# A change to a kernel

A Trainium2 kernel in raw Bass. Each change is traced through the code before it is run; then its result is given, and at the end why.

## The inputs

From the reference program:

~~~python
kernel_name = 'mk_metaformer_d1_conv_nchw256_r2_adef15'
~~~

The reference program's inputs, by name, type and shape:

~~~text
x: float32 [16, 128, 32, 32]
L0_conv_W_qkv: float32 [384, 128]
L0_conv_W_out: float32 [128, 128]
L0_conv_b_out: float32 [128]
L0_conv_g_norm: float32 [128]
L0_conv_g_out: float32 [128]
L0_ffn_gate_w: float32 [128, 8]
L0_ffn_gate_b: float32 [8]
L0_ffn_W1: float32 [8, 128, 256]
L0_ffn_b1: float32 [8, 256]
L0_ffn_W2: float32 [8, 256, 128]
L0_ffn_b2: float32 [8, 128]
~~~

## The kernel

This version passes the check below. Parts that the changes do not touch are left out, as marked.

~~~python
from contextlib import ExitStack
import concourse.bass as bass
from concourse import mybir
ALU = mybir.AluOpType
ACT = mybir.ActivationFunctionType
X_AXIS = mybir.AxisListType.X
F32 = mybir.dt.float32
F32R = mybir.dt.float32r
P = 128
BATCH, CH, TOK = 16, 128, 1024
TILES = TOK // P
HALF = TOK // 2
HT = HALF // P
HEADS, HEAD_DIM = 4, 32
EXPERTS, HIDDEN = 8, 256
# ... lines 16 to 40 stand in the diff
        self.index = pair * 2 + parity
    def plus(self, n):
        return Image(self.pair + (self.parity + n) // 2, (self.parity + n) % 2)
def wait(eng, sem, value):
    if not isinstance(value, int) or value > 0:
        eng.wait_ge(sem, value)
def build(nc, x, w_qkv, w_out, b_out, g_norm, g_out, gate_w, gate_b, w1, b1, w2, b2, out):
# ... lines 48 to 52 left out
    with ExitStack() as ctx:
        def sb(name, shape, dt=F32):
            return ctx.enter_context(nc.sbuf_tensor(name, shape, dt))
        def sem(name):
            return ctx.enter_context(nc.semaphore(name))
        hidden_ps = ctx.enter_context(nc.psum_tensor("hidden_ps", [P, HB, HALF], F32))
        y_ps = ctx.enter_context(nc.psum_tensor("y_ps", [P, 2, HALF], F32))
        ab = ctx.enter_context(nc.psum_tensor("ab", [P, 2, HALF], F32))
# ... lines 61 to 68 left out
        g_out_bc = sb("g_out_bc", [P, P])
        b_out_bc = sb("b_out_bc", [P, P])
        gate_b_bc = sb("gate_b_bc", [P, EXPERTS])
        gate_w_sb = sb("gate_w_sb", [P, EXPERTS])
        w_mean = sb("w_mean", [P, 3])
# ... lines 74 to 76 left out
        wqkv_h = sb("wqkv_h", [P, 3 * P], F32R)
        wqkv_l = sb("wqkv_l", [P, 3 * P], F32R)
        w_out_t = sb("w_out_t", [P, P])
        b1_t = sb("b1_t", [P, EXPERTS * KT])
# ... lines 81 to 86 left out
        xh = sb("xh", [P, TOK], F32R)
        xl = sb("xl", [P, TOK], F32R)
        x_tok = sb("x_tok", [P, 2, TILES, CH])
        bn1 = sb("bn1", [P, TILES, 6])
        st1 = sb("st1", [P, 5, TILES])
        r1 = sb("r1", [P, TILES])
        qkv = sb("qkv", [P, TILES, 3 * P])
        q_stat = sb("q_stat", [P, 3, TILES * HEADS])
        k_part = sb("k_part", [P, P])
        k_max = sb("k_max", [P, 1])
# ... lines 97 to 99 left out
        mix = sb("mix", [P, 2, P])
        q_ch = sb("q_ch", [P, 2, TOK])
        square = sb("square", [P, 2, HALF])
        ss = sb("ss", [P, 2, TILES])
        r_rms = sb("r_rms", [P, TILES])
        x1_tok = sb("x1_tok", [P, TILES, CH])
        bn2 = sb("bn2", [P, TILES, 6])
        st2 = sb("st2", [P, 6, TILES])
        r2 = sb("r2", [P, TILES])
        xf_tok = sb("xf_tok", [P, TILES, CH])
        x1_ch = sb("x1_ch", [P, 2, TOK])
        xf_ch = sb("xf_ch", [P, TOK])
        xfh = sb("xfh", [P, 2, TOK], F32R)
        xfl = sb("xfl", [P, 2, TOK], F32R)
        gate = sb("gate", [P, 6, TILES, EXPERTS])
        gate_stat = sb("gate_stat", [P, 7, TILES])
# ... lines 116 to 122 stand in the diff
        wqkv_c = cw[:, 0, 1, 0:3 * P].rearrange("p (j c) -> p j c", j=3)
        w1_raw = cw[:, 1, 0:4, :].rearrange("p a n -> p (a n)")
        w2_raw = cw[:, 1, 4:8, :].rearrange("p a n -> p (a n)")
        s_load_qkv, s_load_small, s_load_experts = sem("load_qkv"), sem("load_small"), sem("load_experts")
        s_const, s_ident = sem("const_done"), sem("ident_done")
        s_wqkv, s_wtr, s_wready = sem("wqkv_centered"), sem("weights_transposed"), sem("weights_ready")
# ... lines 129 to 131 left out
        s_x_tr = sem("x_transposed")
        s_x_tok = sem("x_tok_done")
        s_st1 = sem("stats1_step")
        s_r1 = sem("r1_done")
        s_qkv_mm, s_qkv = sem("qkv_product"), sem("qkv_scaled")
        s_q_max, s_k_part = sem("q_max"), sem("k_part_max")
        s_q_sub, s_k_sub = sem("q_shifted"), sem("k_shifted")
        s_kt_mm, s_k_max, s_kb_mm = sem("k_max_transposed"), sem("k_max_step"), sem("k_max_spread")
        s_exp = sem("exp_done")
        s_q_sum, s_q_norm = sem("q_sum_step"), sem("q_normalised")
        s_c_mm, s_ctx, s_m_mm, s_mix = sem("context"), sem("context_step"), sem("mix_product"), sem("mix_done")
        s_q_tr, s_q_ch = sem("q_transposed"), sem("q_ch_done")
        s_fin, s_square, s_ss = sem("attention_out"), sem("square_done"), sem("square_sum")
        s_rms, s_y, s_x1 = sem("rms_step"), sem("normed_out"), sem("x1_done")
        s_st2, s_r2, s_xf = sem("stats2_step"), sem("r2_done"), sem("xf_done")
        s_o_tr, s_x1_ch = sem("x1_transposed"), sem("x1_ch_done")
        s_g_tr, s_xf_ch = sem("xf_transposed"), sem("xf_ch_done")
        s_xf_split = sem("xf_split")
# ... lines 150 to 157 stand in the diff
        POOL_CONSTS = 4 + EXPERTS
        CREDIT, STORE_CREDIT = 4, 16
        READ_OUT = {"F0": (s_y, 2, 1), "F1": (s_y, 2, 2), "X0": (s_x_tok, 2, 1), "X1": (s_x_tok, 2, 2),
                    "O0": (s_x1_ch, 2, 1), "O1": (s_x1_ch, 2, 2), "G0": (s_xf_ch, 2, 1), "G1": (s_xf_ch, 2, 2),
                    "L": (s_gate, GATE, 1), "KT": (s_k_max, 2, 1), "KB": (s_k_sub, 1, 1), "W": (s_cw_rows, 1, 1),
# ... lines 163 to 178 stand in the diff
            with eng.Fori(0, BATCH // 2 - 1) as pair:
                for parity in range(2):
# ... lines 181 to 316 left out
        def _(act):
            act.dma_start(w_out_raw[:, :], w_out).then_inc(s_load_small, 16)
            act.dma_start(b1_raw[:, :], b1.rearrange("e (k p) -> (e k) p", p=P)).then_inc(s_load_small, 16)
            act.dma_start(b2_raw[:, :], b2).then_inc(s_load_small, 16)
            act.dma_start(g_out_bc[:, :], g_out.partition_broadcast(P)).then_inc(s_load_small, 16)
# ... lines 322 to 397 stand in the diff
            for i in range(HEADS):
                rows = slice(i * HEAD_DIM, (i + 1) * HEAD_DIM)
                for j in range(HEADS):
                    dve.memset(head_mask[rows, j * HEAD_DIM:(j + 1) * HEAD_DIM],
# ... lines 402 to 408 stand in the diff
            dve.tensor_tensor(wqkv_c, wqkv_raw, g_norm_bc[:, :].unsqueeze(1).broadcast_to((P, 3, P)),
                              ALU.mult).then_inc(s_wqkv, 1)
            dve.wait_ge(s_wqkv, 1)
            dve.tensor_reduce(w_mean[:, :], wqkv_c, X_AXIS, ALU.add).then_inc(s_wqkv, 1)
# ... lines 413 to 429 left out
            def split_experts():
# ... lines 431 to 435 left out
                dve.tensor_tensor(w1l[:, :, :].rearrange("p e n -> p (e n)"), w1_raw, w1f.bitcast(F32),
                                  ALU.subtract).then_inc(s_wsplit, 1)
# ... lines 438 to 445 stand in the diff
                h, e = u // EXPERTS, u % EXPERTS
# ... lines 447 to 513 stand in the diff
                    dve.wait_ge(s_st2, base + k)
                mean_e, m2_e, mean_o, m2_o = (bn2[:, :, k] for k in (1, 2, 4, 5))
                then(dve.tensor_tensor(st2[:, 0, :], mean_e, mean_o, ALU.subtract), 2)
                then(dve.tensor_tensor(st2[:, 4, :], mean_e, mean_o, ALU.add), 3)
                then(dve.tensor_tensor(st2[:, 1, :], m2_e, m2_o, ALU.add), 4)
                dve.tensor_scalar(st2[:, 5, :], st2[:, 4, :], 0.5, None, ALU.mult)
                dve.tensor_scalar(st2[:, 1, :], st2[:, 1, :], 1.0 / CH, LN_T_EPS, ALU.mult, ALU.add).then_inc(s_st2, 1)
                then(dve.scalar_tensor_tensor(out=st2[:, 2, :], in0=st2[:, 0, :], scalar=0.25, in1=st2[:, 0, :],
                                              op0=ALU.mult, op1=ALU.mult), 6)
                dve.tensor_tensor(st2[:, 3, :], st2[:, 1, :], st2[:, 2, :], ALU.add).then_inc(s_st2, 1)
            def stats1(base):
# ... lines 525 to 530 left out
                dve.tensor_scalar(st1[:, 3, :], st1[:, 1, :], 1.0 / CH, RMS_EPS * LN_C_EPS / CH, ALU.mult, ALU.add)
                then(dve.scalar_tensor_tensor(out=st1[:, 2, :], in0=st1[:, 0, :], scalar=0.25, in1=st1[:, 0, :],
# ... lines 533 to 575 stand in the diff
                    dve.wait_ge(s_x_tok, n * 2 + h + 1)
                    if h == 0:
# ... lines 578 to 603 stand in the diff
                if s == DVE_SLOT["k_max"]:
                    dve.wait_ge(s_kt_mm, n + 1)
                    dve.tensor_reduce(k_max[:, :], ab[:, BANK_OF["KT"], 0:P], X_AXIS, ALU.max).then_inc(s_k_max, 1)
                    dve.wait_ge(s_k_max, n * 2 + 1)
                    dve.tensor_scalar(k_diag[:, :], ident[:, :], k_max[:, 0:1], None, ALU.mult).then_inc(s_k_max, 1)
# ... lines 609 to 611 left out
                    dve.tensor_tensor(k, k, ab[:, BANK_OF["KB"], 0:P].unsqueeze(1).broadcast_to((P, TILES, P)),
                                      ALU.subtract).then_inc(s_k_sub, 1)
# ... lines 614 to 620 left out
                if s == DVE_SLOT["ctx"]:
                    dve.wait_ge(s_c_mm, n + 1)
                    wait(dve, s_m_mm, n)
                    wait(dve, s_mix, n)
                    dve.tensor_tensor(ctx_t[:, :], ab[:, BANK_OF["C"], 0:P], head_mask[:, :], ALU.mult).then_inc(s_ctx, 1)
# ... lines 626 to 631 stand in the diff
                                             op1=ALU.add).then_inc(s_mix, 1)
            run(dve, body)
        @block.tensor
        def _(pe):
            def parts(out_ap, lhs, rhs, start, stop):
                (lh, ll), (rh, rl) = lhs, rhs
                pe.matmul(out_ap, lh, rh, start=start, stop=False)
                pe.matmul(out_ap, ll, rh, start=False, stop=False)
                return pe.matmul(out_ap, lh, rl, start=False, stop=stop)
            def up(b, s):
# ... lines 642 to 647 stand in the diff
                      (xfh[:, b.parity, cols], xfl[:, b.parity, cols]), True, True).then_inc(s_up, 1)
            def down(b, s):
                u, e, k = s // KT, s // KT % EXPERTS, s % KT
                if k == 0:
# ... lines 652 to 660 stand in the diff
            for j in range(3):
                last = pe.transpose(ab[:, 0, j * P:(j + 1) * P], wqkv_raw[:, j, :], ident[:, :])
            last.then_inc(s_wtr, 1)
# ... lines 664 to 666 left out
            pe.transpose(ab[:, 1, P:P + n], b1_raw[:, :], ident[0:n, 0:n])
            pe.transpose(ab[:, 1, P + n:P + n + EXPERTS], b2_raw[:, :],
# ... lines 669 to 691 stand in the diff
                                                 mix[:, a2.parity, :], start=True, stop=True)
                            last.then_inc(s_fin, 1)
                        for h in [h for h in range(2) if s == PE_SLOT[f"O{h}"]]:
                            if h == 0:
# ... lines 696 to 714 stand in the diff
                        for h in [h for h in range(2) if s == PE_SLOT[f"X{h}"]]:
                            if h == 0:
                                pe.wait_ge(s_x_in[a1.parity], a1.pair * 16 + 16)
                            turn(f"X{h}", lambda k: x_sb[:, a1.parity, (h * HT + k) * P:(h * HT + k + 1) * P],
                                 s_x_tr)
# ... lines 720 to 729 stand in the diff
                        if s == PE_SLOT["KB"]:
                            pe.wait_ge(s_k_max, n * 2 + 2)
                            pe.matmul(claim("KB")[:, 0:P], ones[:, :], k_diag[:, :], start=True,
                                      stop=True).then_inc(s_kb_mm, 1)
                        if s == PE_SLOT["C"]:
                            pe.wait_ge(s_exp, n * 2 + 2)
                            bank = claim("C")
# ... lines 737 to 743 left out
                        if s == PE_SLOT["M"]:
                            pe.wait_ge(s_ctx, n * 2 + 1)
                            pe.matmul(claim("M")[:, 0:P], ctx_t[:, :], w_out_t[:, :], start=True,
                                      stop=True).then_inc(s_m_mm, 1)
                        for h in [h for h in range(2) if s == PE_SLOT[f"T{h}"]]:
# ... lines 749 to 760 stand in the diff
                        up(a2, s)
            run(pe, body)
# ... lines 763 to 783 left out
~~~

## The check

Each version is built for the chip and then run in the instruction-level simulator with its race detector on. The run must end, and the outputs must be finite and agree with the reference within bounds. A version can fail by a data race, a semaphore race, a deadlock, NaN or inf, wrong values, a read of memory that it has not written, or a refusal by the build. The simulator fills memory that was never written with NaN and refuses most reads of bytes that still belong to an earlier tile.

## Change 1, to the kernel above

~~~diff
--- before.py
+++ after.py
@@ -16,25 +16,28 @@
 KT = HIDDEN // P
 SLOTS = 2 * EXPERTS * KT
 UNITS = 2 * EXPERTS
-AHEAD = 3
+AHEAD = 4
+LOW_AHEAD = 3
 WB = 4
 HB = 4
+GB = 8
+PICKS = 2
 LN_C_EPS, LN_T_EPS, RMS_EPS = 1e-6, 1e-5, 1e-12
 PE_SLOT = {"F0": 0, "F1": 1, "X0": 7, "X1": 8, "O0": 9, "O1": 10, "G0": 12, "G1": 13, "Q0": 14, "Q1": 14,
-           "Q2": 15, "Q3": 15, "Q4": 16, "Q5": 16, "Q6": 17, "Q7": 17, "L": 18, "KT": 20, "KB": 22, "W": 25,
-           "C": 26, "T0": 27, "M": 28, "T1": 28}
+           "Q2": 15, "Q3": 15, "Q4": 16, "Q5": 16, "Q6": 17, "Q7": 17, "L": 18, "KT": 20, "KB": 22, "W": 28.5,
+           "C": 26, "M": 27, "T0": 28, "T1": 28}
 ACT_SLOT = {"square0": 1, "square1": 2, "x_tok0": 8, "x_tok1": 9, "x1_ch0": 10, "x1_ch1": 11, "xf_ch0": 13,
-            "xf_ch1": 14, "exp": 23, "cw_rows": 26, "q_ch0": 28, "q_ch1": 29}
-DVE_SLOT = {"ss0": 2, "ss1": 3, "norm0": 5, "norm1": 6, "bn2_0": 8, "bn2_1": 9, "bn1_0": 10, "xf": 11, "bn1_1": 12,
+            "xf_ch1": 14, "exp": 23, "cw_rows": 29.5, "q_ch0": 28, "q_ch1": 29}
+BANK_OF = {"F0": 0, "F1": 1, "X0": 0, "X1": 1, "O0": 0, "O1": 1, "G0": 0, "G1": 1, "Q0": 0, "Q1": 1, "Q2": 0, "Q3": 1, "Q4": 0, "Q5": 1, "Q6": 0, "Q7": 1, "L": 0, "KT": 1, "KB": 0, "W": 1, "C": 0, "M": 1, "T0": 0, "T1": 1}
+DVE_SLOT = {"ss0": 2, "ss1": 3, "norm0": 5, "norm1": 6, "bn2_0": 8, "bn2_1": 9, "stats2": 9, "bn1_0": 10, "xf0": 11, "xf1": 11, "bn1_1": 12, "stats1": 12,
             "qkv0": 14, "qkv1": 14, "qkv2": 15, "qkv3": 15, "qkv4": 16, "qkv5": 16, "qkv6": 17, "qkv7": 17,
-            "scores": 18, "q_max": 19, "k_part": 20, "k_max": 21, "k_shift": 22, "pick0": 24, "q_sum": 25,
-            "pick1": 24, "pick2": 24, "ctx": 27, "mix": 29}
+            "scores": 18, "q_max": 19, "k_part": 20, "k_max": 21, "k_shift": 22, "pick": 23.5, "q_sum": 25,
+            "ctx": 27, "mix": 29}
 POOL_SLOT = {"rms": 3, "x_high": 5, "x_low": 6, "x1": 7, "r2": 10, "r1": 12, "xf_high": 14, "xf_low": 15,
              "q_shift": 20, "q_norm": 25}
+STAGE_1 = ("X0", "X1", "Q0", "Q1", "Q2", "Q3", "Q4", "Q5", "Q6", "Q7", "KT", "KB", "C", "M", "T0", "T1")
 STAGE_2 = ("F0", "F1", "O0", "O1", "G0", "G1", "L", "W")
-BANK_USES = [(name, n % 2, 2 if name in STAGE_2 else 1) for n, name in enumerate(
-    sorted(PE_SLOT, key=lambda name: (PE_SLOT[name], name not in STAGE_2, list(PE_SLOT).index(name))))]
-BANK_OF = {name: bank for name, bank, _ in BANK_USES}
+BANK_ORDER = sorted(STAGE_2 + STAGE_1, key=lambda name: PE_SLOT[name])
 class Image:
     def __init__(self, pair, parity):
         self.pair, self.parity = pair, parity
@@ -116,7 +119,8 @@
         cw_tok = sb("cw_tok", [P, 2, EXPERTS, TILES])
         cw_rows = sb("cw_rows", [EXPERTS * TILES, P])
         cw = sb("cw", [P, 2, EXPERTS, HALF])
-        gh = sb("gh", [P, HB, HALF], F32R)
+        gelu = sb("gelu", [P, HB, HALF])
+        gh = sb("gh", [P, GB, HALF], F32R)
         gl = sb("gl", [P, HB, HALF], F32R)
         weighted = sb("weighted", [P, WB, HALF])
         wqkv_raw = cw[:, 0, 0, 0:3 * P].rearrange("p (j c) -> p j c", j=3)
@@ -150,8 +154,8 @@
         s_lg_mm, s_gate, s_gate_exp = sem("logits"), sem("gate_step"), sem("gate_exp")
         s_cw_mm, s_cw_rows, s_scratch = sem("cw_transposed"), sem("cw_rows_done"), sem("cw_in_dram")
         s_cw_in = [[sem(f"cw_in{h}{q}") for q in range(2)] for h in range(2)]
-        s_up, s_gelu, s_hi, s_lo = sem("up_done"), sem("gelu_done"), sem("high_done"), sem("low_done")
-        s_down, s_weighted, s_added = sem("down_done"), sem("weighted_done"), sem("added_done")
+        s_up, s_gelu, s_lo, s_down = sem("up_done"), sem("gelu_done"), sem("low_done"), sem("down_done")
+        s_weighted, s_added = sem("weighted_done"), sem("added_done")
         s_out = [[sem(f"stored{p}{h}") for h in range(2)] for p in range(2)]
         ST1, ST2, GATE = 5, 7, 19
         WREADY = 7
@@ -163,16 +167,21 @@
                     "C": (s_ctx, 2, 2), "T0": (s_q_ch, 2, 1), "M": (s_mix, 1, 1), "T1": (s_q_ch, 2, 2)}
         READ_OUT.update({f"Q{t}": (s_qkv, TILES, t + 1) for t in range(TILES)})
         def last_read_of(name, a1, a2):
-            order = [n for n, bank, _ in BANK_USES if bank == BANK_OF[name]]
-            stage = {n: st for n, _, st in BANK_USES}
-            image = {1: a1, 2: a2}
+            def stage(n):
+                return 2 if n in STAGE_2 else 1
+            order = [n for n in BANK_ORDER if BANK_OF[n] == BANK_OF[name]]
+            image = {1: None if a1 is None else a1.index, 2: None if a2 is None else a2.index}
+            before = {1: (BATCH if a1 is None else a1.index) - 1, 2: -1 if a2 is None else a2.index - 1}
             for n in reversed(order[:order.index(name)]):
-                if image[stage[n]] is not None:
+                if image[stage(n)] is not None:
                     s, per, k = READ_OUT[n]
-                    return s, image[stage[n]].index * per + k
-            s, per, k = READ_OUT[order[-1]]
-            before = (a1.index if a1 is not None else BATCH) - 1
-            return s, before * per + k
+                    return s, image[stage(n)] * per + k
+            for n in reversed(order):
+                index = before[stage(n)]
+                if not isinstance(index, int) or index >= 0:
+                    s, per, k = READ_OUT[n]
+                    return s, index * per + k
+            return None, 0
         def run(eng, body):
             body(None, Image(0, 0), None)
             body(None, Image(0, 1), Image(0, 0))
@@ -322,76 +331,76 @@
             act.dma_start(b_out_bc[:, :], b_out.partition_broadcast(P)).then_inc(s_load_small, 16)
             act.dma_start(gate_b_bc[:, :], gate_b.partition_broadcast(P)).then_inc(s_load_small, 16)
             act.dma_start(gate_w_sb[:, :], gate_w).then_inc(s_load_small, 16)
-            def gelu(b, s):
+            def gelu_high(b, s):
                 act.wait_ge(s_up, b.index * SLOTS + s + 1)
-                bank = hidden_ps[:, s % HB, :]
-                act.activation(bank, bank, ACT.Gelu, bias=b1_t[:, s % UNITS:s % UNITS + 1]).then_inc(s_gelu, 1)
-            def high(b, s):
-                act.wait_ge(s_gelu, b.index * SLOTS + s + 1)
-                act.activation(gh[:, s % HB, :], hidden_ps[:, s % HB, :], ACT.Copy).then_inc(s_hi, 1)
+                act.activation(gh[:, s % GB, :], hidden_ps[:, s % HB, :], ACT.Gelu, bias=b1_t[:, s % UNITS:s % UNITS + 1])
+            def gelu_full(b, s):
+                wait(act, s_lo, b.index * SLOTS + s + 1 - HB)
+                act.activation(gelu[:, s % HB, :], hidden_ps[:, s % HB, :], ACT.Gelu,
+                               bias=b1_t[:, s % UNITS:s % UNITS + 1]).then_inc(s_gelu, 1)
             def body(b, a1, a2):
-                for s in range(SLOTS):
-                    if a2 is not None:
-                        n = a2.index
-                        for h in [h for h in range(2) if s == ACT_SLOT[f"square{h}"]]:
-                            act.wait_ge(s_fin, n * 2 + h + 1)
-                            act.activation(square[:, h, :], ab[:, BANK_OF[f"F{h}"], :], ACT.Square).then_inc(s_square, 1)
-                        for h in [h for h in range(2) if s == ACT_SLOT[f"x1_ch{h}"]]:
-                            if h == 0:
-                                for k in range(2):
-                                    act.wait_ge(s_out[a2.parity][k], a2.pair * 16 + STORE_CREDIT)
-                            act.wait_ge(s_o_tr, n * 2 + h + 1)
-                            act.activation(x1_ch[:, a2.parity, h * HALF:(h + 1) * HALF],
-                                           ab[:, BANK_OF[f"O{h}"], :], ACT.Copy).then_inc(s_x1_ch, 1)
-                        for h in [h for h in range(2) if s == ACT_SLOT[f"xf_ch{h}"]]:
-                            act.wait_ge(s_g_tr, n * 2 + h + 1)
-                            if h == 0:
-                                wait(act, s_xf_split, n * 2)
-                                wait(act, s_lg_mm, n)
-                            act.activation(xf_ch[:, h * HALF:(h + 1) * HALF], ab[:, BANK_OF[f"G{h}"], :], ACT.Copy).then_inc(s_xf_ch, 1)
-                        if s == ACT_SLOT["exp"]:
-                            act.wait_ge(s_gate, n * GATE + 3)
-                            act.activation(gate[:, 1, :, :], gate[:, 0, :, :], ACT.Exp).then_inc(s_gate_exp, 1)
-                        if s == ACT_SLOT["cw_rows"]:
-                            wait(act, s_scratch, n * 16)
-                            act.wait_ge(s_cw_mm, n + 1)
-                            act.activation(cw_rows[:, :], ab[0:EXPERTS * TILES, BANK_OF["W"], 0:P],
-                                           ACT.Copy).then_inc(s_cw_rows, 1)
-                    if a1 is not None:
-                        n = a1.index
-                        for h in [h for h in range(2) if s == ACT_SLOT[f"x_tok{h}"]]:
-                            if h == 0:
-                                wait(act, s_x1, n - 1)
-                            act.wait_ge(s_x_tr, n * 2 + h + 1)
-                            act.activation(x_tok[:, a1.parity, h * HT:(h + 1) * HT, :].rearrange("p t c -> p (t c)"),
-                                           ab[:, BANK_OF[f"X{h}"], :], ACT.Copy).then_inc(s_x_tok, 1)
-                        if s == ACT_SLOT["exp"]:
-                            for sem_sub, j in ((s_q_sub, 0), (s_k_sub, 1)):
-                                act.wait_ge(sem_sub, n + 1)
-                                part = qkv[:, :, j * P:(j + 1) * P]
-                                act.activation(part, part, ACT.Exp).then_inc(s_exp, 1)
-                        for h in [h for h in range(2) if s == ACT_SLOT[f"q_ch{h}"]]:
-                            act.wait_ge(s_q_tr, n * 2 + h + 1)
-                            if h == 0:
-                                wait(act, s_fin, (n - 1) * 2)
-                            act.activation(q_ch[:, a1.parity, h * HALF:(h + 1) * HALF], ab[:, BANK_OF[f"T{h}"], :],
-                                           ACT.Copy).then_inc(s_q_ch, 1)
-                    if b is not None:
-                        if s + AHEAD < SLOTS:
-                            gelu(b, s + AHEAD)
-                        elif a2 is not None:
-                            gelu(a2, s + AHEAD - SLOTS)
-                        if s + AHEAD - 1 < SLOTS:
-                            high(b, s + AHEAD - 1)
-                        elif a2 is not None:
-                            high(a2, s + AHEAD - 1 - SLOTS)
+                for slot in range(SLOTS):
+                    def of_slot(part):
+                        if b is not None:
+                            if slot + AHEAD < SLOTS:
+                                part(b, slot + AHEAD)
+                            elif a2 is not None:
+                                part(a2, slot + AHEAD - SLOTS)
+                    steps(slot, a1, a2)
+                    of_slot(gelu_high)
+                    steps(slot + 0.5, a1, a2)
+                    of_slot(gelu_full)
                 if b is None and a2 is not None:
                     act.wait_ge(s_wready, WREADY)
-                    gelu(a2, 0)
-                    gelu(a2, 1)
-                    high(a2, 0)
-                    gelu(a2, 2)
-                    high(a2, 1)
+                    for s in range(AHEAD):
+                        gelu_high(a2, s)
+                        gelu_full(a2, s)
+            def steps(s, a1, a2):
+                if a2 is not None:
+                    n = a2.index
+                    for h in [h for h in range(2) if s == ACT_SLOT[f"square{h}"]]:
+                        act.wait_ge(s_fin, n * 2 + h + 1)
+                        act.activation(square[:, h, :], ab[:, BANK_OF[f"F{h}"], :], ACT.Square).then_inc(s_square, 1)
+                    for h in [h for h in range(2) if s == ACT_SLOT[f"x1_ch{h}"]]:
+                        if h == 0:
+                            for k in range(2):
+                                act.wait_ge(s_out[a2.parity][k], a2.pair * 16 + STORE_CREDIT)
+                        act.wait_ge(s_o_tr, n * 2 + h + 1)
+                        act.activation(x1_ch[:, a2.parity, h * HALF:(h + 1) * HALF],
+                                       ab[:, BANK_OF[f"O{h}"], :], ACT.Copy).then_inc(s_x1_ch, 1)
+                    for h in [h for h in range(2) if s == ACT_SLOT[f"xf_ch{h}"]]:
+                        act.wait_ge(s_g_tr, n * 2 + h + 1)
+                        if h == 0:
+                            wait(act, s_xf_split, n * 2)
+                            wait(act, s_lg_mm, n)
+                        act.activation(xf_ch[:, h * HALF:(h + 1) * HALF], ab[:, BANK_OF[f"G{h}"], :], ACT.Copy).then_inc(s_xf_ch, 1)
+                    if s == ACT_SLOT["exp"]:
+                        act.wait_ge(s_gate, n * GATE + 3)
+                        act.activation(gate[:, 1, :, :], gate[:, 0, :, :], ACT.Exp).then_inc(s_gate_exp, 1)
+                    if s == ACT_SLOT["cw_rows"]:
+                        wait(act, s_scratch, n * 16)
+                        act.wait_ge(s_cw_mm, n + 1)
+                        act.activation(cw_rows[:, :], ab[0:EXPERTS * TILES, BANK_OF["W"], 0:P],
+                                       ACT.Copy).then_inc(s_cw_rows, 1)
+                if a1 is not None:
+                    n = a1.index
+                    for h in [h for h in range(2) if s == ACT_SLOT[f"x_tok{h}"]]:
+                        if h == 0:
+                            wait(act, s_x1, n - 1)
+                        act.wait_ge(s_x_tr, n * 2 + h + 1)
+                        act.activation(x_tok[:, a1.parity, h * HT:(h + 1) * HT, :].rearrange("p t c -> p (t c)"),
+                                       ab[:, BANK_OF[f"X{h}"], :], ACT.Copy).then_inc(s_x_tok, 1)
+                    if s == ACT_SLOT["exp"]:
+                        for sem_sub, j in ((s_q_sub, 0), (s_k_sub, 1)):
+                            act.wait_ge(sem_sub, n + 1)
+                            part = qkv[:, :, j * P:(j + 1) * P]
+                            act.activation(part, part, ACT.Exp).then_inc(s_exp, 1)
+                    for h in [h for h in range(2) if s == ACT_SLOT[f"q_ch{h}"]]:
+                        act.wait_ge(s_q_tr, n * 2 + h + 1)
+                        if h == 0:
+                            wait(act, s_fin, (n - 1) * 2)
+                        act.activation(q_ch[:, a1.parity, h * HALF:(h + 1) * HALF], ab[:, BANK_OF[f"T{h}"], :],
+                                       ACT.Copy).then_inc(s_q_ch, 1)
             run(act, body)
         @block.vector
         def _(dve):
@@ -402,7 +411,9 @@
                                float(HEAD_DIM) ** -0.5 if i == j else 0.0)
             dve.memset(cw_tok[:, 1, :, :], 0.0)
             dve.memset(w_mean[:, 0:1], 0.0).then_inc(s_weighted, CREDIT)
+            dve.memset(w_mean[:, 1:2], 0.0).then_inc(s_down, CREDIT)
             dve.wait_ge(s_weighted, CREDIT)
+            dve.wait_ge(s_down, CREDIT)
             dve.wait_ge(s_const, POOL_CONSTS)
             dve.wait_ge(s_ident, 2)
             dve.wait_ge(s_load_qkv, 32)
@@ -438,8 +449,9 @@
                 dve.tensor_tensor(w2l[:, :, :].rearrange("p e n -> p (e n)"), w2_raw, w2f.bitcast(F32),
                                   ALU.subtract).then_inc(s_wsplit, 1)
             def low(b, s):
-                dve.wait_ge(s_hi, b.index * SLOTS + s + 1)
-                dve.tensor_tensor(gl[:, s % HB, :], hidden_ps[:, s % HB, :], gh[:, s % HB, :].bitcast(F32),
+                dve.wait_ge(s_down, b.index * SLOTS + s + 1 - HB + CREDIT)
+                dve.wait_ge(s_gelu, b.index * SLOTS + s + 1)
+                dve.tensor_tensor(gl[:, s % HB, :], gelu[:, s % HB, :], gh[:, s % GB, :].bitcast(F32),
                                   ALU.subtract).then_inc(s_lo, 1)
             def weigh(b, s):
                 u = s // KT
@@ -447,67 +459,72 @@
                 if e % 4 == 0:
                     dve.wait_ge(s_cw_in[h][e // 4], b.index * 16 + 16)
                 dve.wait_ge(s_added, b.index * UNITS + u + 1 - WB + CREDIT)
-                dve.wait_ge(s_down, b.index * UNITS + u + 1)
+                dve.wait_ge(s_down, b.index * SLOTS + s + 1 + CREDIT)
                 dve.scalar_tensor_tensor(out=weighted[:, u % WB, :], in0=y_ps[:, u % 2, :], scalar=b2_t[:, e:e + 1],
                                          in1=cw[:, h, e, :], op0=ALU.add, op1=ALU.mult).then_inc(s_weighted, 1)
             def body(b, a1, a2):
-                for s in range(SLOTS):
-                    if a2 is not None:
-                        n = a2.index
-                        for h in [h for h in range(2) if s == DVE_SLOT[f"ss{h}"]]:
-                            if h == 0:
-                                wait(dve, s_rms, n * 2)
-                            dve.wait_ge(s_square, n * 2 + h + 1)
-                            dve.tensor_reduce(ss[:, 0, h * HT:(h + 1) * HT],
-                                              square[:, h, :].rearrange("p (t c) -> p t c", c=CH),
-                                              X_AXIS, ALU.add).then_inc(s_ss, 1)
-                        for h in [h for h in range(2) if s == DVE_SLOT[f"norm{h}"]]:
-                            dve.wait_ge(s_rms, n * 2 + 2)
-                            if h == 0:
-                                wait(dve, s_o_tr, n * 2)
-                                wait(dve, s_xf, n)
-                            for t in range(h * HT, (h + 1) * HT):
-                                k = t - h * HT
-                                last = dve.scalar_tensor_tensor(
-                                    out=x1_tok[:, t, :], in0=ab[:, BANK_OF[f"F{h}"], k * P:(k + 1) * P], scalar=r_rms[:, t:t + 1],
-                                    in1=g_out_bc[:, :], op0=ALU.mult, op1=ALU.mult)
-                            last.then_inc(s_y, 1)
-                        for h in [h for h in range(2) if s == DVE_SLOT[f"bn2_{h}"]]:
-                            dve.wait_ge(s_x1, n + 1)
-                            if h == 0:
-                                wait(dve, s_r2, n)
-                            for t in range(h * HT, (h + 1) * HT):
-                                last = dve.bn_stats(bn2[:, t, :], x1_tok[:, t, :])
-                        if s == DVE_SLOT["bn2_1"]:
-                            base = n * ST2
-                            last.then_inc(s_st2, 1)
-                            dve.wait_ge(s_st2, base + 1)
-                            stats2(base)
-                        if s == DVE_SLOT["xf"]:
-                            dve.wait_ge(s_r2, n + 1)
-                            wait(dve, s_g_tr, n * 2)
-                            for t in range(TILES):
-                                last = dve.tensor_scalar(xf_tok[:, t, :], x1_tok[:, t, :], st2[:, 5, t:t + 1],
-                                                         r2[:, t:t + 1], ALU.subtract, ALU.mult)
-                            last.then_inc(s_xf, 1)
-                        if s == DVE_SLOT["scores"]:
-                            gate_scores(n)
-                        for k in [k for k in range(3) if s == DVE_SLOT[f"pick{k}"]]:
-                            gate_pick(n, k)
-                    if a1 is not None:
-                        attention(s, a1, a2)
+                for slot in range(SLOTS):
+                    steps(slot, a1, a2)
                     if b is not None:
-                        if s + AHEAD - 1 < SLOTS:
-                            low(b, s + AHEAD - 1)
+                        if slot + LOW_AHEAD < SLOTS:
+                            low(b, slot + LOW_AHEAD)
                         elif a2 is not None:
-                            low(a2, s + AHEAD - 1 - SLOTS)
-                        if s % KT == KT - 1:
-                            weigh(b, s)
+                            low(a2, slot + LOW_AHEAD - SLOTS)
+                    steps(slot + 0.5, a1, a2)
+                    if b is not None and slot % KT == KT - 1:
+                        weigh(b, slot)
                 if b is None and a2 is None:
                     split_experts()
                 if b is None and a2 is not None:
-                    low(a2, 0)
-                    low(a2, 1)
+                    for s in range(LOW_AHEAD):
+                        low(a2, s)
+            def steps(s, a1, a2):
+                if a2 is not None:
+                    n = a2.index
+                    for h in [h for h in range(2) if s == DVE_SLOT[f"ss{h}"]]:
+                        if h == 0:
+                            wait(dve, s_rms, n * 2)
+                        dve.wait_ge(s_square, n * 2 + h + 1)
+                        dve.tensor_reduce(ss[:, 0, h * HT:(h + 1) * HT],
+                                          square[:, h, :].rearrange("p (t c) -> p t c", c=CH),
+                                          X_AXIS, ALU.add).then_inc(s_ss, 1)
+                    for h in [h for h in range(2) if s == DVE_SLOT[f"norm{h}"]]:
+                        dve.wait_ge(s_rms, n * 2 + 2)
+                        if h == 0:
+                            wait(dve, s_o_tr, n * 2)
+                            wait(dve, s_xf, n * 2)
+                        for t in range(h * HT, (h + 1) * HT):
+                            k = t - h * HT
+                            last = dve.scalar_tensor_tensor(
+                                out=x1_tok[:, t, :], in0=ab[:, BANK_OF[f"F{h}"], k * P:(k + 1) * P], scalar=r_rms[:, t:t + 1],
+                                in1=g_out_bc[:, :], op0=ALU.mult, op1=ALU.mult)
+                        last.then_inc(s_y, 1)
+                    for h in [h for h in range(2) if s == DVE_SLOT[f"bn2_{h}"]]:
+                        dve.wait_ge(s_x1, n + 1)
+                        if h == 0:
+                            wait(dve, s_r2, n)
+                        for t in range(h * HT, (h + 1) * HT):
+                            last = dve.bn_stats(bn2[:, t, :], x1_tok[:, t, :])
+                        if h == 1:
+                            last.then_inc(s_st2, 1)
+                    if s == DVE_SLOT["stats2"]:
+                        dve.wait_ge(s_st2, n * ST2 + 1)
+                        stats2(n * ST2)
+                    for h in [h for h in range(2) if s == DVE_SLOT[f"xf{h}"]]:
+                        if h == 0:
+                            dve.wait_ge(s_r2, n + 1)
+                            wait(dve, s_g_tr, n * 2)
+                        for t in range(h * HT, (h + 1) * HT):
+                            last = dve.tensor_scalar(xf_tok[:, t, :], x1_tok[:, t, :], st2[:, 5, t:t + 1],
+                                                     r2[:, t:t + 1], ALU.subtract, ALU.mult)
+                        last.then_inc(s_xf, 1)
+                    if s == DVE_SLOT["scores"]:
+                        gate_scores(n)
+                    first = 4 + int((s - DVE_SLOT["pick"]) * 2) * PICKS
+                    for k in range(max(first, 4), min(first + PICKS, GATE + 1)):
+                        gate_pick(n, k)
+                if a1 is not None:
+                    attention(s, a1, a2)
             def stats2(base):
                 def then(ins, k):
                     ins.then_inc(s_st2, 1)
@@ -533,43 +550,60 @@
                                               op0=ALU.mult, op1=ALU.mult), 3)
                 then(dve.tensor_tensor(st1[:, 2, :], st1[:, 2, :], st1[:, 3, :], ALU.add), 4)
                 dve.tensor_scalar(st1[:, 4, :], st1[:, 2, :], 1.0 + RMS_EPS / CH, None, ALU.mult).then_inc(s_st1, 1)
-            def gate_step(n, k, ins):
-                ins.then_inc(s_gate, 1)
-                dve.wait_ge(s_gate, n * GATE + k)
             def over_experts(k):
                 return gate_stat[:, k, :].unsqueeze(2).broadcast_to((P, TILES, EXPERTS))
             def gate_scores(n):
                 logits = ab[:, BANK_OF["L"], 0:TILES * EXPERTS].rearrange("p (t e) -> p t e", e=EXPERTS)
                 dve.wait_ge(s_lg_mm, n + 1)
-                gate_step(n, 1, dve.tensor_tensor(gate[:, 2, :, :], logits, gate_b_bc[:, :].unsqueeze(1).broadcast_to(
-                    (P, TILES, EXPERTS)), ALU.add))
-                gate_step(n, 2, dve.tensor_reduce(gate_stat[:, 0, :], gate[:, 2, :, :], X_AXIS, ALU.max))
+                dve.tensor_tensor(gate[:, 2, :, :], logits, gate_b_bc[:, :].unsqueeze(1).broadcast_to(
+                    (P, TILES, EXPERTS)), ALU.add).then_inc(s_gate, 1)
+                dve.wait_ge(s_gate, n * GATE + 1)
+                dve.tensor_reduce(gate_stat[:, 0, :], gate[:, 2, :, :], X_AXIS, ALU.max).then_inc(s_gate, 1)
+                dve.wait_ge(s_gate, n * GATE + 2)
                 dve.tensor_tensor(gate[:, 0, :, :], gate[:, 2, :, :], over_experts(0), ALU.subtract).then_inc(s_gate, 1)
-            def gate_pick(n, part):
+            def gate_pick(n, k):
                 ranks = rank[:, :].unsqueeze(1).broadcast_to((P, TILES, EXPERTS))
-                g = lambda k: gate[:, k, :, :]
-                if part == 0:
+                exps, probs, first, rest, second = (gate[:, i, :, :] for i in range(1, 6))
+                def maximum(j, src):
+                    return dve.tensor_reduce(gate_stat[:, j, :], src, X_AXIS, ALU.max)
+                if k == 4:
                     dve.wait_ge(s_gate_exp, n + 1)
-                    gate_step(n, 4, dve.tensor_reduce(gate_stat[:, 1, :], g(1), X_AXIS, ALU.add))
-                    gate_step(n, 5, dve.reciprocal(gate_stat[:, 2, :], gate_stat[:, 1, :]))
-                    gate_step(n, 6, dve.tensor_tensor(g(2), g(1), over_experts(2), ALU.mult))
-                if part == 1:
-                    gate_step(n, 7, dve.tensor_reduce(gate_stat[:, 3, :], g(2), X_AXIS, ALU.max))
-                    gate_step(n, 8, dve.tensor_tensor(g(3), g(2), over_experts(3), ALU.is_equal))
-                    gate_step(n, 9, dve.tensor_tensor(g(3), g(3), ranks, ALU.mult))
-                    gate_step(n, 10, dve.tensor_reduce(gate_stat[:, 4, :], g(3), X_AXIS, ALU.max))
-                    gate_step(n, 11, dve.tensor_tensor(g(3), g(3), over_experts(4), ALU.is_equal))
-                if part == 2:
-                    gate_step(n, 12, dve.scalar_tensor_tensor(out=g(4), in0=g(3), scalar=-2.0, in1=g(2),
-                                                              op0=ALU.mult, op1=ALU.add))
-                    gate_step(n, 13, dve.tensor_reduce(gate_stat[:, 5, :], g(4), X_AXIS, ALU.max))
-                    gate_step(n, 14, dve.tensor_tensor(g(5), g(4), over_experts(5), ALU.is_equal))
-                    gate_step(n, 15, dve.tensor_tensor(g(5), g(5), ranks, ALU.mult))
-                    gate_step(n, 16, dve.tensor_reduce(gate_stat[:, 6, :], g(5), X_AXIS, ALU.max))
-                    gate_step(n, 17, dve.tensor_tensor(g(5), g(5), over_experts(6), ALU.is_equal))
-                    gate_step(n, 18, dve.tensor_tensor(g(3), g(3), g(5), ALU.add))
+                    step = dve.tensor_reduce(gate_stat[:, 1, :], exps, X_AXIS, ALU.add)
+                else:
+                    dve.wait_ge(s_gate, n * GATE + k - 1)
+                if k == 5:
+                    step = dve.reciprocal(gate_stat[:, 2, :], gate_stat[:, 1, :])
+                if k == 6:
+                    step = dve.tensor_tensor(probs, exps, over_experts(2), ALU.mult)
+                if k == 7:
+                    step = maximum(3, probs)
+                if k == 8:
+                    step = dve.tensor_tensor(first, probs, over_experts(3), ALU.is_equal)
+                if k == 9:
+                    step = dve.tensor_tensor(first, first, ranks, ALU.mult)
+                if k == 10:
+                    step = maximum(4, first)
+                if k == 11:
+                    step = dve.tensor_tensor(first, first, over_experts(4), ALU.is_equal)
+                if k == 12:
+                    step = dve.scalar_tensor_tensor(out=rest, in0=first, scalar=-2.0, in1=probs, op0=ALU.mult,
+                                                    op1=ALU.add)
+                if k == 13:
+                    step = maximum(5, rest)
+                if k == 14:
+                    step = dve.tensor_tensor(second, rest, over_experts(5), ALU.is_equal)
+                if k == 15:
+                    step = dve.tensor_tensor(second, second, ranks, ALU.mult)
+                if k == 16:
+                    step = maximum(6, second)
+                if k == 17:
+                    step = dve.tensor_tensor(second, second, over_experts(6), ALU.is_equal)
+                if k == 18:
+                    step = dve.tensor_tensor(first, first, second, ALU.add)
+                if k == 19:
                     wait(dve, s_cw_mm, n)
-                    dve.tensor_tensor(cw_tok[:, 0, :, :].rearrange("p e t -> p t e"), g(3), g(2), ALU.mult).then_inc(s_gate, 1)
+                    step = dve.tensor_tensor(cw_tok[:, 0, :, :].rearrange("p e t -> p t e"), first, probs, ALU.mult)
+                step.then_inc(s_gate, 1)
             def attention(s, a1, a2):
                 n = a1.index
                 for h in [h for h in range(2) if s == DVE_SLOT[f"bn1_{h}"]]:
@@ -578,26 +612,26 @@
                         wait(dve, s_r1, n)
                     for t in range(h * HT, (h + 1) * HT):
                         last = dve.bn_stats(bn1[:, t, :], x_tok[:, a1.parity, t, :])
-                if s == DVE_SLOT["bn1_1"]:
-                    last.then_inc(s_st1, 1)
+                    if h == 1:
+                        last.then_inc(s_st1, 1)
+                if s == DVE_SLOT["stats1"]:
                     dve.wait_ge(s_st1, n * ST1 + 1)
                     stats1(n * ST1)
-                if True:
-                    for t in [t for t in range(TILES) if s == DVE_SLOT[f"qkv{t}"]]:
-                        if t == 0:
-                            dve.wait_ge(s_r1, n + 1)
-                            wait(dve, s_c_mm, n)
-                            wait(dve, s_q_tr, n * 2)
-                        dve.wait_ge(s_qkv_mm, n * TILES + t + 1)
-                        bank = BANK_OF[f"Q{t}"]
-                        dve.tensor_scalar(qkv[:, t, :], ab[:, bank, 0:3 * P], r1[:, t:t + 1], None,
-                                          ALU.mult).then_inc(s_qkv, 1)
+                for t in [t for t in range(TILES) if s == DVE_SLOT[f"qkv{t}"]]:
+                    if t == 0:
+                        dve.wait_ge(s_r1, n + 1)
+                        wait(dve, s_c_mm, n)
+                        wait(dve, s_q_tr, n * 2)
+                    dve.wait_ge(s_qkv_mm, n * TILES + t + 1)
+                    dve.tensor_scalar(qkv[:, t, :], ab[:, BANK_OF[f"Q{t}"], 0:3 * P], r1[:, t:t + 1], None,
+                                      ALU.mult).then_inc(s_qkv, 1)
                 if s == DVE_SLOT["q_max"]:
                     dve.wait_ge(s_qkv, n * TILES + TILES)
                     dve.tensor_reduce(q_stat[:, 0, :].rearrange("p (t h) -> p t h", h=HEADS),
                                       qkv[:, :, 0:P].rearrange("p t (h d) -> p t h d", d=HEAD_DIM),
                                       X_AXIS, ALU.max).then_inc(s_q_max, 1)
                 if s == DVE_SLOT["k_part"]:
+                    dve.wait_ge(s_qkv, n * TILES + TILES)
                     wait(dve, s_kt_mm, n)
                     dve.tensor_reduce(k_part[:, :], qkv[:, :, P:2 * P].rearrange("p t c -> p c t"),
                                       X_AXIS, ALU.max).then_inc(s_k_part, 1)
@@ -626,6 +660,7 @@
                     dve.reciprocal(k_recip[:, :], ab[:, BANK_OF["C"], P:P + 1]).then_inc(s_ctx, 1)
                 if s == DVE_SLOT["mix"]:
                     dve.wait_ge(s_m_mm, n + 1)
+                    dve.wait_ge(s_ctx, n * 2 + 2)
                     wait(dve, s_fin, (n - 1) * 2)
                     dve.scalar_tensor_tensor(out=mix[:, a1.parity, :], in0=ab[:, BANK_OF["M"], 0:P],
                                              scalar=k_recip[:, 0:1], in1=b_out_bc[:, :], op0=ALU.mult,
@@ -642,6 +677,7 @@
                 e, k, h = s // KT % EXPERTS, s % KT, s // UNITS
                 if s == 0:
                     pe.wait_ge(s_xf_split, b.index * 2 + 2)
+                wait(pe, s_gelu, b.index * SLOTS + s + 1 - HB)
                 cols = slice(h * HALF, (h + 1) * HALF)
                 rows = slice(k * P, (k + 1) * P)
                 parts(hidden_ps[:, s % HB, :], (w1h[:, e, rows], w1l[:, e, rows]),
@@ -652,9 +688,8 @@
                     pe.wait_ge(s_weighted, b.index * UNITS + u - 1 + CREDIT)
                 pe.wait_ge(s_lo, b.index * SLOTS + s + 1)
                 last = parts(y_ps[:, u % 2, :], (w2h[:, e * KT + k, :], w2l[:, e * KT + k, :]),
-                             (gh[:, s % HB, :], gl[:, s % HB, :]), k == 0, k == KT - 1)
-                if k == KT - 1:
-                    last.then_inc(s_down, 1)
+                             (gh[:, s % GB, :], gl[:, s % HB, :]), k == 0, k == KT - 1)
+                last.then_inc(s_down, 1)
             pe.wait_ge(s_wqkv, 6)
             pe.wait_ge(s_ident, 2)
             pe.wait_ge(s_const, POOL_CONSTS)
@@ -669,23 +704,24 @@
                          ident[0:EXPERTS, 0:EXPERTS]).then_inc(s_wtr, 1)
             pe.wait_ge(s_wready, WREADY)
             def body(b, a1, a2):
-                def claim(name):
+                def claim(name, known=()):
                     s, count = last_read_of(name, a1, a2)
-                    wait(pe, s, count)
+                    if s is not None and s not in known:
+                        wait(pe, s, count)
                     return ab[:, BANK_OF[name], :]
                 def turn(name, src, done):
                     bank = claim(name)
                     for k in range(HT):
                         last = pe.transpose(bank[:, k * P:(k + 1) * P], src(k), ident[:, :])
                     last.then_inc(done, 1)
-                for s in range(SLOTS):
+                def steps(s):
                     if a2 is not None:
                         n = a2.index
                         for h in [h for h in range(2) if s == PE_SLOT[f"F{h}"]]:
                             if h == 0:
                                 pe.wait_ge(s_mix, n + 1)
                                 pe.wait_ge(s_q_ch, n * 2 + 2)
-                            bank = claim(f"F{h}")
+                            bank = claim(f"F{h}", known=(s_mix, s_q_ch) if h == 0 else ())
                             for k in range(HT):
                                 t = h * HT + k
                                 last = pe.matmul(bank[:, k * P:(k + 1) * P], q_ch[:, a2.parity, t * P:(t + 1) * P],
@@ -696,19 +732,18 @@
                                 pe.wait_ge(s_x1, n + 1)
                             turn(f"O{h}", lambda k: x1_tok[:, h * HT + k, :], s_o_tr)
                         for h in [h for h in range(2) if s == PE_SLOT[f"G{h}"]]:
-                            if h == 0:
-                                pe.wait_ge(s_xf, n + 1)
+                            pe.wait_ge(s_xf, n * 2 + h + 1)
                             turn(f"G{h}", lambda k: xf_tok[:, h * HT + k, :], s_g_tr)
                         if s == PE_SLOT["L"]:
                             pe.wait_ge(s_xf_ch, n * 2 + 2)
-                            bank = claim("L")
+                            bank = claim("L", known=(s_xf_ch,))
                             for t in range(TILES):
                                 last = pe.matmul(bank[:, t * EXPERTS:(t + 1) * EXPERTS], xf_ch[:, t * P:(t + 1) * P],
                                                  gate_w_sb[:, :], start=True, stop=True)
                             last.then_inc(s_lg_mm, 1)
                         if s == PE_SLOT["W"]:
                             pe.wait_ge(s_gate, n * GATE + GATE)
-                            pe.transpose(claim("W")[:, 0:P],
+                            pe.transpose(claim("W", known=(s_gate,))[:, 0:P],
                                          cw_tok[:, :, :, :].rearrange("p a e t -> p (a e t)"), ident[:, :]).then_inc(s_cw_mm, 1)
                     if a1 is not None:
                         n = a1.index
@@ -720,10 +755,9 @@
                         for t in [t for t in range(TILES) if s == PE_SLOT[f"Q{t}"]]:
                             if t == 0:
                                 pe.wait_ge(s_x_split, n * 2 + 2)
-                            if True:
-                                cols = slice(t * P, (t + 1) * P)
-                                parts(claim(f"Q{t}")[:, 0:3 * P], (xh[:, cols], xl[:, cols]),
-                                      (wqkv_h[:, :], wqkv_l[:, :]), True, True).then_inc(s_qkv_mm, 1)
+                            cols = slice(t * P, (t + 1) * P)
+                            parts(claim(f"Q{t}")[:, 0:3 * P], (xh[:, cols], xl[:, cols]),
+                                  (wqkv_h[:, :], wqkv_l[:, :]), True, True).then_inc(s_qkv_mm, 1)
                         if s == PE_SLOT["KT"]:
                             pe.wait_ge(s_k_part, n + 1)
                             pe.transpose(claim("KT")[:, 0:P], k_part[:, :], ident[:, :]).then_inc(s_kt_mm, 1)
@@ -749,12 +783,16 @@
                             if h == 0:
                                 pe.wait_ge(s_q_norm, n + 1)
                             turn(f"T{h}", lambda k: qkv[:, h * HT + k, 0:P], s_q_tr)
+                for slot in range(SLOTS):
+                    steps(slot)
                     if b is not None:
-                        if s + AHEAD < SLOTS:
-                            up(b, s + AHEAD)
+                        if slot + AHEAD < SLOTS:
+                            up(b, slot + AHEAD)
                         elif a2 is not None:
-                            up(a2, s + AHEAD - SLOTS)
-                        down(b, s)
+                            up(a2, slot + AHEAD - SLOTS)
+                    steps(slot + 0.5)
+                    if b is not None:
+                        down(b, slot)
                 if b is None and a2 is not None:
                     pe.wait_ge(s_wsplit, 4)
                     for s in range(AHEAD):
~~~

### Trace

**Step 1. Hunks in order.**
- Constants: AHEAD 3→4; LOW_AHEAD 3, GB 8 and PICKS 2 are new. W moves to 28.5, M/T0/T1 to 27/28/28, cw_rows to 29.5, pick to 23.5. Banks become an explicit table.
- Buffers: `gelu` [P,4,512] is new (8 KiB); `gh` grows from 4 to 8 slots (+8 KiB).
- Semaphores: s_hi goes; s_down now counts slots.
- `last_read_of` is rewritten per stage.
- ACT: two Gelu reads of each hidden bank replace Gelu in place plus Copy; half-slot steps.
- DVE: credit of 4 on s_down; `low` reads `gelu`; `weigh` waits per slot; s_xf counts two per image; `gate_pick` works by k.
- PE: `up` waits s_gelu, `down` increments each slot, claims get `known`, half-slot steps.

**Step 2. hidden_ps, 4 banks.** SLOTS = 32. Is bank s%4 free when `up(s)` writes it? `wait(pe, s_gelu, b.index * SLOTS + s + 1 - HB)`: s=4 of image 0 needs 1, which is gelu_full(0). Both ACT reads of that bank precede the increment, since gelu_high is issued first and ScalarE's queue is strict FIFO. In the prologue s=0..3 gives -3..0, skipped by `wait`, and the four banks are fresh. At slot 28 up(a2,0) needs a2.index*32-3, the count after gelu_full(b,28). The removed s_hi wait has no reader left, because nothing rereads the bank after gelu_full.

**Step 3. gh, 8 slots.** gelu_high has no wait on gh's old reader. Can gelu_high(8) overwrite gh[0] while down(0) reads it? It waits s_up ≥ 9. PE issues up(8) in slot 4, after down(0..3); the TensorE page says matmuls start and complete in program order. down(0) itself waited for low(0) through `pe.wait_ge(s_lo, ...)`. So both readers are finished. Across images the distance stays 8: up(a2,0) in slot 28 follows down(b,24), the old owner of slot 0.

gelu_high carries no increment: does low(s) see gh? low waits s_gelu ≥ s+1, from gelu_full(s), next on the same strict FIFO engine. The page calls an increment on an engine instruction a completion signal; with FIFO order the earlier activation lies behind it.

**Step 4. gelu and gl, 4 slots.** gelu_full(s) waits s_lo ≥ s-3, i.e. low(s-4) has read that slot. low(s) writes gl[s%4] after `s_down ≥ s+1-HB+CREDIT`: s=4 needs 5, the credit 4 plus down(0). s=0..3 need 1..4, all met by the credit. Could PE increments meet the credit's own wait? DVE waits s_down ≥ 4 before any low, and down needs s_lo, so no PE increment exists yet. weigh(1) needs 6 = 4 + down(0), down(1). y_ps: down at k=0 still waits s_weighted.

**Step 5. Circular waits in the expert pipe.** PE slot t: up(t+4) needs gelu_full(t), issued in ACT slot t-4. down(t) needs low(t), in DVE slot t-3, which needs down(t-4) and gelu_full(t). ACT slot t needs up(t+4) in PE slot t and low(t). Every edge points backward or within the slot, without closing. Prologue: PE does up 0..3, ACT both Gelus for 0..3, DVE low 0..2; the loop continues with up(4), low(3). Nothing is skipped or doubled.

**Step 6. Attention banks.** Bank 0 order: F0,X0,O0,G0,Q0,Q2,Q4,Q6,L,KB,C,T0. Bank 1: F1,X1,O1,G1,Q1,Q3,Q5,Q7,KT,M,T1,W.
- X0 in the first body: all indices before are -1, so (None, 0); the weight transposes are covered by `s_wready`.
- F0 claims T0 of a1-1 = a2: s_q_ch 2n+1. It is in `known`, and 2n+2 was just waited.
- F1 claims W of the prior a2 (s_cw_rows, a2.index). With a2=0 W is skipped and T1's s_q_ch ≥ 2 is used.
- KB claims L's read (s_gate, 19n+1); T0 claims C's second read (s_ctx 2n+2); T1 claims M's (s_mix n+1).
- L with a1 absent claims G0, s_xf_ch, covered by 2n+2. W with a1 absent claims G1.

Dropped waits are each covered by a larger wait on the same semaphore just before.

**Step 7. The end of a body, the tightest region.** T1 in PE slot 28 waits mix, placed in DVE slot 29. Does DVE reach it? Before it comes low(31), needing down(27) and gelu_full(31); the latter needs up(31), all from slot 27. weigh(27) needs down(27), and M in PE slot 27 needs ctx, which precedes weigh(27) on DVE. So mix is reached before PE leaves slot 28.

W at 28.5 waits s_q_ch from q_ch1 in ACT slot 29. ACT first does gelu_high(a2,0), needing up(a2,0). PE issues that after steps(28) and before steps(28.5), so it is there. gelu_full(a2,0) needs low(b,28) from DVE slot 25. Then q_ch1 runs, W runs, and PE continues to down(28). cw_rows at 29.5 follows gelu_high(a2,1), whose up is in PE slot 29, after W. No cycle closes.

**Step 8. Gate picks.** At s=23 first is 2 and range(4,4) is empty. 23.5 gives k=4,5; 24 gives 6,7; 27 gives 18,19; 27.5 gives range(20,20), empty. Scores give 3 increments and picks 16, so 19 = GATE. Each k≥5 waits 19n+k-1; k=4 waits s_gate_exp, which ACT raises in slot 23. The planes 1..5 unpack to the same planes as before. W waits 19n+19.

**Step 9. s_xf doubled.** norm waits 2n, G_h waits 2n+h+1. A Pool wait on s_xf could have gone stale, but Pool's lines are left out. The hazard it would guard closes anyway: Pool's r2 result for the next image depends on the stats, issued on DVE after both xf halves. stats2 and stats1 still follow their own `then_inc` waits. The mix now also waits s_ctx 2n+2 before using k_recip.

**Step 10. Legality and space.** ACT writes gh as F32R to SBUF from PSUM; low reads two SBUF tensors at partition 0. PSUM holds 4+2+2 = 8 banks. The printed SBUF tensors sum to 161,904 bytes per partition; the left-out ones include x_sb and four weight halves, so the full total cannot be formed. Their likely sizes put it a little above 200 KiB, against about 208 usable.

**Step 11. Weighing.** No fault was found. The riskiest new access is gelu_high's unguarded write to gh, closed by `act.wait_ge(s_up, b.index * SLOTS + s + 1)` together with PE's order of down(s-8) before up(s). The residual risks are the unseen space total and unseen users of s_xf. The forecast is a pass.

Verdict before the run: it passes the check (chance of passing: 84 in 100).

### Result

The version passed the check.

## Why change 1 passed

A near version failed with a data race:

~~~text
RaceCondition: Single-core race (core 0)
READ(xf_tok) without proper synchronization with prior op WRITE(xf_tok) which is DVE instruction #101, but this READ is only synchronized with DVE instructions through #100.
Prior Instruction I-1682 : DVE TensorScalarPtr out=[dt.float32@xf_tok_set+512:[[1024, 128], [1, 128]]] in=[dt.float32@x1_tok_set+512:[[1024, 128], [1, 128]], dt.float32@st2_set+44:[[48, 128], [1, 1]], dt.float32@r2_set+4:[[8, 128], [1, 1]]] op0=AluOpType.subtract reverse0=False op1=AluOpType.mult reverse1=False apply_transpose=False is_tensor_scalar_addr=False is_scalar_tensor_tensor=False is_tensor_tensor_scan=False negate_second_output=False 
[cut]
~~~

From that version to this one (the hunks that bear on the fault; 7 others are left out):

~~~diff
--- before.py
+++ after.py
@@ -731,6 +733,5 @@
                             turn(f"O{h}", lambda k: x1_tok[:, h * HT + k, :], s_o_tr)
                         for h in [h for h in range(2) if s == PE_SLOT[f"G{h}"]]:
-                            if h == 0:
-                                pe.wait_ge(s_xf, n + 1)
+                            pe.wait_ge(s_xf, n * 2 + h + 1)
                             turn(f"G{h}", lambda k: xf_tok[:, h * HT + k, :], s_g_tr)
                         if s == PE_SLOT["L"]:
~~~

The change splits the write of `xf_tok` into halves `xf0` and `xf1`, each ending in `last.then_inc(s_xf, 1)`, so one image adds 2 to `s_xf` where the old kernel added 1 after all eight tiles. The consumers must count in the same unit. `pe.wait_ge(s_xf, n * 2 + h + 1)` does: for image 0, G0 waits for 1 (tiles 0–3) and G1 for 2 (tiles 4–7).

The near version kept the split writes but had `if h == 0:` with `pe.wait_ge(s_xf, n + 1)`. For image 0 that is 1, met by the first half, and G1 waited for nothing more. Its message names the write: `xf_tok_set+512` is 4 × 128, `st2_set+44` is 5 × 8 + 4 and `r2_set+4` is 4, so this is tile 4, the first of the second half. "Only synchronized with DVE instructions through #100" fits the wait ending at the first half. The reader is cut; likely it is a G1 transpose on the PE. In the old kernel the wait `n + 1` was enough because the single increment came after tile 7.

The rule comes from the code and the message: when a producer increments twice per image, each wait must count the half that it reads. For image 1 the old wait of 2 would be met by image 0's second half (not run).

The trace in hindsight. The forecast was right. Step 9 holds the deciding line, "G_h waits 2n+h+1", but only quotes it: it does not run G1 for image 0 (needs 2, which tile 7's increment supplies). Step 11 ranks the `gh` write as riskiest instead. The recounts agree: 161,904 bytes for the printed tensors, low(4) needing 5, weigh(1) needing 6, picks 4 to 19.

Step 3 infers from the ScalarE queue that gelu_high has finished when gelu_full increments; the Trainium skill gives FIFO queueing, not completion order there, so for the chip this stays inferred. Steps 9 (Pool's use of `s_xf`) and 10 (sizes of unseen tensors) rest on left-out lines; the pass settles that the space fits and that the simulator sees no race there.

To carry over. When a change splits one semaphore increment per image into one per half, recompute every wait on that semaphore for each half and for the first two images, including reads that formerly relied on an earlier half's wait.
